# A change to a kernel

A Trainium2 kernel in raw Bass for eight cores. Each change is traced through the code before it is run; then its result is given, and at the end why.

## The inputs

From the reference program:

~~~python
kernel_name = 'mk_seq_preln_d1_jaxref_1024_4d04ab'
def setup_inputs(seed: int = 0):
    np.random.seed(seed)
    _w = jnp.asarray
    def _L0_attn_setup():
        import jax, jax.numpy as jnp
        import numpy as np
        B, S, D = (2, 2048, 1024)
        H = 16
        DH = D // H
        key = jax.random.key(seed)
        k1, k2, k3, k4 = jax.random.split(key, 4)
        scale = 0.02
        x = jax.random.normal(k1, (B, S, D), dtype=jnp.float32)
        W_query = jax.random.normal(k2, (D, D), dtype=jnp.float32) * scale
        W_key = jax.random.normal(k3, (D, D), dtype=jnp.float32) * scale
        W_value = jax.random.normal(k4, (D, D), dtype=jnp.float32) * scale
        return {'x': x, 'W_query': W_query, 'W_key': W_key, 'W_value': W_value}
    _L0_attn_in = _L0_attn_setup()
    def _L0_ffn_setup():
        import jax, jax.numpy as jnp
        import numpy as np
        B, S, D_MODEL, D_HIDDEN = (4, 2048, 1024, 4096)
        def act_quant(x):
            scale = 127.0 / jnp.clip(jnp.max(jnp.abs(x), axis=-1, keepdims=True), 1e-05)
            return jnp.clip(jnp.round(x * scale), -128, 127) / scale
        def weight_quant(w):
            scale = 1.0 / jnp.clip(jnp.mean(jnp.abs(w)), 1e-05)
            return jnp.clip(jnp.round(w * scale), -1, 1) / scale
        def bit_linear(x, w):
            xq = x + jax.lax.stop_gradient(act_quant(x) - x)
            wq = w + jax.lax.stop_gradient(weight_quant(w) - w)
            return jnp.einsum('bsd,hd->bsh', xq, wq)
        def depthwise_conv1d(x_bcl, w, b):
            y = jax.lax.conv_general_dilated(x_bcl, w, window_strides=(1,), padding=[(1, 1)], dimension_numbers=('NCH', 'OIH', 'NCH'), feature_group_count=x_bcl.shape[1])
            return y + b[None, :, None]
        key = jax.random.key(seed)
        ks = jax.random.split(key, 5)
        lim1 = 1.0 / np.sqrt(D_MODEL)
        lim2 = 1.0 / np.sqrt(D_HIDDEN)
        limc = 1.0 / np.sqrt(3.0)
        return {'x': jax.random.normal(ks[0], (B, S, D_MODEL), dtype=jnp.float32), 'w1': jax.random.uniform(ks[1], (D_HIDDEN, D_MODEL), jnp.float32, -lim1, lim1), 'conv_w': jax.random.uniform(ks[2], (D_HIDDEN, 1, 3), jnp.float32, -limc, limc), 'conv_b': jax.random.uniform(ks[3], (D_HIDDEN,), jnp.float32, -limc, limc), 'w2': jax.random.uniform(ks[4], (D_MODEL, D_HIDDEN), jnp.float32, -lim2, lim2)}
    _L0_ffn_in = _L0_ffn_setup()
    _d = {
        "L0_attn_x": _L0_attn_in["x"],
        "L0_attn_W_query": _L0_attn_in["W_query"],
        "L0_attn_W_key": _L0_attn_in["W_key"],
        "L0_attn_W_value": _L0_attn_in["W_value"],
        "L0_ffn_w1": _L0_ffn_in["w1"],
        "L0_ffn_conv_w": _L0_ffn_in["conv_w"],
        "L0_ffn_conv_b": _L0_ffn_in["conv_b"],
        "L0_ffn_w2": _L0_ffn_in["w2"],
    }
    _x0 = _d["L0_attn_x"]
    _d["L0_attn_x"] = jax.random.normal(jax.random.fold_in(jax.random.key(seed), 1), (8, 2048, 1024), dtype=_x0.dtype)
    del _x0
    return _d
~~~

## The kernel

This version passes the check below. Parts that the changes do not touch are left out, as marked.

~~~python
from contextlib import ExitStack
import numpy as np
import concourse.bass as bass
import concourse.mybir as mybir
from concourse.bass_utils import run_bass_kernel_spmd
F32 = mybir.dt.float32
BF16 = mybir.dt.bfloat16
F16 = mybir.dt.float16
F8 = mybir.dt.float8e4
I16 = mybir.dt.int16
AF = mybir.ActivationFunctionType
ALU = mybir.AluOpType
AX = mybir.AxisListType
S = 2048
# ... lines 15 to 20 left out
GRP = 256
# ... lines 22 to 25 left out
NP = 8
# ... lines 27 to 29 left out
    at = {"full": ((0, kc, 512),), "a": ((0, 4 * t, 512),),
          "b": ((0, 4 * t + 1, 384), (384, 4 * t + 3, 128)),
          "c": ((256, 4 * t + 2, 256),)}[kind]
# ... lines 33 to 40 left out
UNITS = [(t, i) + u for t in range(4) for i, u in enumerate(units_of(t))]
UN = len(UNITS)
NU = NP * UN
FIRST = [n for n, (t, i, kind, at) in enumerate(UNITS) if i == 0]
LAST = FIRST[1:] + [UN]
def unit_of(u):
    hp, s = divmod(u, UN)
    return (hp,) + UNITS[s]
def masked_before(u):
    hp, s = divmod(u, UN)
# ... lines 51 to 56 stand in the diff
            if value_slot(u) == slot]
def build_program():
    nc = bass.Bass("TRN2", target_bir_lowering=False)
    x_h = nc.dram_tensor("x", [S, D], F32, kind="ExternalInput").ap()
    wqk_h = nc.dram_tensor("wqk", [NP, 2, 128, D], F32, kind="ExternalInput").ap()
# ... lines 62 to 77 left out
    with es:
        def sem(name):
            return es.enter_context(nc.semaphore(name))
        def sb(name, shape, dt, at=es):
            return at.enter_context(nc.sbuf_tensor(name, shape, dt))
        def ps(name, shape, dt, at=es):
# ... lines 84 to 90 left out
        d_wb = [sem("d_wb0"), sem("d_wb1")]
# ... lines 92 to 110 left out
        v_q = sem("v_q")
        a_k = sem("a_k")
# ... lines 113 to 119 stand in the diff
        t_pv = sem("t_pv")
# ... lines 121 to 126 stand in the diff
        v_eps2 = sem("v_eps2")
        a_rstd2 = sem("a_rstd2")
# ... lines 129 to 151 left out
        a_own = sem("a_own")
# ... lines 153 to 158 left out
        smalls = sb("smalls", [128, 96], F32)
# ... lines 160 to 174 left out
        wbuf = sb("wbuf", [128, 2 * 2048], F32, esA)
# ... lines 176 to 179 left out
        qn = sb("qn", [128, 8], F32, esA)
        kn = sb("kn", [128, 8], F32, esA)
        kmin = sb("kmin", [128, 8], F32, esA)
        nbias = sb("nbias", [128, 8], F32, esA)
# ... lines 184 to 221 left out
        psD = ps("psD", [128, 512], F32, esB)
        psM = [ps(f"psM{i}", [128, 512], F32, esB) for i in range(4)]
# ... lines 224 to 241 stand in the diff
            return t8s[:, (i % 2) * 2048:(i % 2 + 1) * 2048]
        def x1_tile(st):
# ... lines 244 to 254 left out
        def tokens(e, st):
            if st < 5:
                e.wait_ge(g_x1, 4 * (NP - 1) + st // 4 + 1)
# ... lines 258 to 277 left out
        MAXED = (1, 2)
        LASTQ = 8 * (NGRP - 1)
# ... lines 280 to 286 stand in the diff
        def x1_spilled(e):
            for t in range(4):
                e.wait_ge(d_x1s[t], 16)
        @block.sync
        def _(e):
# ... lines 292 to 294 left out
            def load_wv(n):
                e.dma_start(
                    out=wv_quarter(n).rearrange("p (c d) -> p c d", d=D),
                    in_=wv_h[256 * n:256 * (n + 1), :]
                    .rearrange("(c p) d -> p c d", p=128)
# ... lines 300 to 306 stand in the diff
                else:
                    src = w1q_h[i // 2, :, 2048 * (i % 2):2048 * (i % 2 + 1)]
                e.dma_start(out=wbuf_slot(k), in_=src).then_inc(d_wb[k % 2], 16)
# ... lines 310 to 321 left out
            e.dma_start(out=onesf[:], in_=onesf_h[:]).then_inc(d_const, 16)
            e.dma_start(out=negm[:], in_=negm_h[:]).then_inc(d_const, 16)
# ... lines 324 to 330 stand in the diff
                    dst = t2scr[:, 2048 * (i - 16):2048 * (i - 15)]
                e.dma_start(out=dst, in_=t8s_slot(i)).then_inc(d_wo[i % 2], 16)
# ... lines 333 to 339 left out
            for k in range(NSTEP):
# ... lines 341 to 343 left out
                if k == 63:
                    e.wait_ge(t_sc, UN * (NP - 1))
                    e.dma_start(out=convw[:], in_=convw_h[:]).then_inc(d_conv, 16)
                    e.dma_start(out=convb[:], in_=convb_h[:]).then_inc(d_conv, 16)
                if k == 62:
                    e.wait_ge(t_qk, 8 * NP)
                    e.wait_ge(t_nrm, 8 * NP)
# ... lines 351 to 410 left out
        def _(e):
# ... lines 412 to 423 left out
            def square(c, w):
# ... lines 425 to 427 left out
                if w == 0:
                    e.wait_ge(v_q, c + 1)
                    src = q_chunk(c)
                else:
                    e.wait_ge(a_k, c + 1)
# ... lines 433 to 438 stand in the diff
                sl = pt_unit(u).rearrange("p (h w) -> p h w", w=512)
                for n, (x0, kc, width) in enumerate(at):
                    part = sl[:, :, x0:x0 + 128]
                    inst = e.tensor_tensor(
                        part, part,
                        maskt[:].unsqueeze(1).to_broadcast([128, 2, 128]),
                        ALU.mult)
                inst.then_inc(g_mask, 1)
            def add_ctx(hp, t):
                it = 4 * hp + t
                e.wait_ge(v_epi, it + 1)
                xsl = x1[:, 4 * t * D:(4 * t + 4) * D].rearrange(
                    "p (m d) -> p m d", d=D)
                for m in range(4):
                    xm = xsl[:, m, 128 * hp:128 * (hp + 1)]
                    inst = e.tensor_tensor(
                        xm, xm, ctx[:, 512 * (it % 2) + 128 * m:
                                    512 * (it % 2) + 128 * (m + 1)], ALU.add)
                inst.then_inc(g_x1, 1)
            def spill_x1(t):
                e.wait_ge(g_x1, 4 * (NP - 1) + t + 1)
# ... lines 460 to 464 left out
            def round_first(st):
                e.wait_ge(v_lnc, 1)
                e.wait_ge(g_x1, 4 * (NP - 1) + 1)
                e.wait_ge(t_sc, UN * (NP - 1))
                e.wait_ge(t_nrm, 8 * NP)
                if st >= 1:
                    e.wait_ge(g_xqs, st)
                e.tensor_scalar(xqf[:, (st % 2) * D:(st % 2 + 1) * D],
                                x1_tile(st), lcol(0, 8, 3)[:, st:st + 1],
                                lcol(0, 9, 3)[:, st:st + 1],
                                ALU.mult, ALU.add).then_inc(g_xqf, 1)
            def place_xqs(st):
                i = 0 if st < 3 else (st - 1) // 2
                j = st if st < 3 else (st - 1) % 2
                if st < 3:
                    e.wait_ge(g_xqf, st + 1)
                else:
                    e.wait_ge(a_xqf, st - 2)
                if st >= 2:
                    e.wait_ge(t_xqtr, st - 1)
                e.tensor_scalar(xqs[:, (st % 2) * D:(st % 2 + 1) * D],
                                xqf[:, (st % 2) * D:(st % 2 + 1) * D],
                                lcol(i, 10, 3)[:, j:j + 1],
                                lcol(i, 11, 3)[:, j:j + 1],
                                ALU.mult, ALU.add).then_inc(g_xqs, 1)
            def place_guards():
                e.wait_ge(t_qk, 8 * NP)
# ... lines 492 to 511 left out
            load_wqk(1, 0)
            square(0, 0)
# ... lines 514 to 519 stand in the diff
            load_wqk(2, 0)
# ... lines 521 to 532 stand in the diff
                    square(4 * (hp + 1) + s // 9, 1)
                for t in range(4):
                    if s == (8, 15, 25, 4)[t]:
                        if t < 3 and hp < NP:
# ... lines 537 to 539 left out
                        if t < 3 and hp == NP - 1:
                            spill_x1(t)
                        if t == 3 and hp == NP:
# ... lines 543 to 551 stand in the diff
                if hp < NP - 2 and s == 28:
                    cast_wqk(hp + 2, 1)
                    if hp + 3 < NP:
                        load_wqk(hp + 3, 0)
            attention_over(e)
            def add_taps(q):
                for j in range(4):
# ... lines 559 to 561 left out
                    e.tensor_tensor(hs_quad(q)[:, part], hs_quad(q)[:, part],
                                    tb_quad(q)[:, part],
                                    ALU.add).then_inc(g_add, 1)
            def scale_h(q):
                at = (q // 8 % 2) * GRP
                e.wait_ge(a_srow, q // 8 + 1)
                for j in range(4):
                    part = hs_quad(q)[:, GRP * j:GRP * (j + 1)]
                    inst = e.tensor_tensor(part, part, srow[:, at:at + GRP],
                                           ALU.mult)
                inst.then_inc(g_mul, 1)
            for G in range(NGRP + 1):
                for b in range(8):
                    if G < NGRP and 8 * G + b != 8 * NGRP - 1:
                        add_taps(8 * G + b)
                    if b == TAKEN[G > 0] + 1 and G < 7:
                        place_xqs(2 * G + 3)
                    if b == TAKEN[G > 0] + 2 and G < 6:
                        place_xqs(2 * G + 4)
# ... lines 581 to 588 left out
        def _(e):
            def turn_ln(st):
# ... lines 591 to 593 left out
                for c in range(8):
                    at = (st % 2) * D + 128 * c
                    inst = e.transpose(psTr[st % 2][:, 128 * c:128 * (c + 1)],
                                       lnst[:, at:at + 128], idbf[:])
                inst.then_inc(t_lntr, 1)
            def values(st):
                e.wait_ge(v_lnT, st + 1)
                e.wait_ge(a_wv, 4)
                e.wait_ge(g_wv, 4)
                for nh in range(2):
                    n = 2 * st + nh
                    if n >= 3:
                        m = n - 3
                        if m % 2 == 0:
                            e.wait_ge(v_v, m // 2 + 1)
                        else:
                            e.wait_ge(a_v, m // 2 + 1)
                    for kc in range(8):
                        inst = e.matmul(
                            psV[n % 3][:],
                            ln1T[:, S * kc + 128 * st:S * kc + 128 * (st + 1)],
                            Wvb[:, D * kc + 512 * nh:D * kc + 512 * (nh + 1)],
                            start=(kc == 0), stop=(kc == 7))
                    inst.then_inc(t_v, 1)
            def project(c, w, part, parts, bank):
                hp = c // 4
                if part == 0:
                    e.wait_ge(g_wqk, 2 * hp + w + 1)
                    if w == 0 and 1 <= c <= 4:
                        e.wait_ge(v_q, c)
                    if w == 1 and 1 <= c <= 3:
                        e.wait_ge(a_k, c)
                    if w == 0 and c >= 5:
                        e.wait_ge(v_nrm, 2 * c - 1)
                    if w == 1 and c >= 4:
                        e.wait_ge(v_nrm, 2 * c)
                each = 8 // parts
                for kc in range(each * part, each * (part + 1)):
                    at = ((hp % 2) * 2 + w) * D + 128 * kc
                    x0 = S * kc + 512 * (c % 4)
                    inst = e.matmul(bank[:], wqkb[:, at:at + 128],
                                    ln1T[:, x0:x0 + 512],
                                    start=(kc == 0), stop=(kc == 7))
                if part == parts - 1:
                    inst.then_inc(t_qk, 1)
            def norms(c, w):
                e.wait_ge(g_sq, 2 * c + w + 1)
                if c <= 3 and 2 * c + w >= 1:
                    e.wait_ge(v_nrm, 2 * c + w)
                if c >= 4 and w == 0:
# ... lines 644 to 657 stand in the diff
            def scores(u):
                hp, t, i, kind, at = unit_of(u)
                qk = (qkE, qkO)[hp % 2]
                if u >= 2:
                    e.wait_ge(a_exp, u - 1)
                bP = psS[u % 2]
                masked = hp >= PM and kind != "full"
                for x0, kc, n in at:
                    k0 = S + 128 * kc
                    q0 = 512 * (t + 1) - n
                    for h in range(2):
                        inst = e.matmul(bP[:, 512 * h + x0:512 * h + x0 + n],
# ... lines 670 to 674 left out
                if masked:
                    for x0, kc, n in at:
                        for h in range(2):
                            inst = e.matmul(
# ... lines 679 to 681 left out
                inst.then_inc(t_sc, 1)
            def context(u):
# ... lines 684 to 688 left out
                else:
                    e.wait_ge(a_exp, u + 1)
                for h in range(2):
                    for x0, kc, n in at:
                        v0 = (kc * H + 2 * hp + h) * VW
                        for k in range(n // 128):
                            m = 4 - n // 128 + k
                            p0 = 512 * h + x0 + 128 * k
                            inst = e.matmul(
# ... lines 698 to 700 left out
                                stop=(u % UN == LAST[t] - 1 and m == 3),
                                skip_group_check=True)
                inst.then_inc(t_pv, 1)
            def filler(s):
                if s == 0:
                    e.wait_ge(v_nrm, 8 * NP - 1)
                if s == 9:
                    e.wait_ge(v_nrm, 8 * NP)
                e.matmul((psQK, psN)[s >= 9][:], idbf[:], vaug[:, 0:512],
                         start=True, stop=True, skip_group_check=True)
            def transpose_xq(st):
                e.wait_ge(g_xqs, st + 1)
                if st >= 5:
                    e.wait_ge(a_srow, (st - 3) // 2)
                if st == 0:
                    e.wait_ge(v_nrm, 8 * NP)
                if 1 <= st <= 3:
                    e.wait_ge(v_xqT, st)
                if st >= 4:
                    e.wait_ge(a_xqT, st - 3)
                for c in range(8):
                    at = (st % 2) * D + 128 * c
                    inst = e.transpose(psTb[:, 128 * c:128 * (c + 1)],
                                       xqs[:, at:at + 128], idbf[:])
                inst.then_inc(t_xqtr, 1)
# ... lines 726 to 728 left out
            for st in range(NT):
                values(st)
# ... lines 731 to 745 left out
            e.wait_ge(v_q, 4)
            e.wait_ge(a_k, 4)
            for slot in range(NU + 6):
                hp, s = divmod(slot, UN)
                i, k = divmod(s, 9)
                c = 4 * (hp + 1) + i
                if slot < NU:
                    if s in FIRST:
                        e.wait_ge(v_q, 4 * hp + FIRST.index(s) + 1)
                        e.wait_ge(a_k, 4 * hp + FIRST.index(s) + 1)
                    scores(slot)
                for u in units_valued_in(slot):
# ... lines 758 to 776 stand in the diff
                if q % 8 == 0:
                    e.wait_ge(v_xqT, 3)
                    if q >= 8:
                        e.wait_ge(a_xqT, min(2 * (q // 8), NT - 3))
                for j in range(4):
# ... lines 782 to 785 left out
                    for kc in range(8):
                        at = (q % 3) * 4096 + 512 * kc + 128 * j
                        x0 = (S + 2) * kc + GRP * (q // 8)
                        inst = e.matmul(psM[j][:, 0:GRP + 2],
# ... lines 790 to 792 left out
                    inst.then_inc(t_mm1, 1)
            def second(g, b):
# ... lines 795 to 802 left out
                for kc in range(16 * half, 16 * half + 16):
                    at = GRP * kc + 128 * m
                    inst = e.matmul(psO[n][:], hq_of(g)[:, at:at + 128],
# ... lines 806 to 808 left out
                if half == 1:
                    inst.then_inc(t_mm2, 1)
# ... lines 811 to 841 left out
        def _(e):
            own = 0
            def norm1(st):
                nonlocal own
                a = 8 * (st % 4)
                e.wait_ge(v_eps, st + 1)
                e.activation(out=lnA[:, a + 4:a + 5], in_=lnA[:, a + 2:a + 3],
                             func=AF.Ln).then_inc(a_own, 1)
                own += 1
                e.wait_ge(a_own, own)
                e.activation(out=lnA[:, a + 5:a + 6], in_=lnA[:, a + 4:a + 5],
                             func=AF.Exp, scale=-0.5).then_inc(a_own, 1)
                own += 1
                e.wait_ge(a_own, own)
                e.activation(out=lnA[:, a + 6:a + 7], in_=lnA[:, a + 3:a + 4],
                             func=AF.Identity,
                             scale=lnA[:, a + 5:a + 6]).then_inc(a_own, 1)
                own += 1
                e.wait_ge(a_own, own)
                if st >= 2:
                    e.wait_ge(t_lntr, st - 1)
                e.activation(out=lnst[:, (st % 2) * D:(st % 2 + 1) * D],
                             in_=x1_tile(st), func=AF.Identity,
                             scale=lnA[:, a + 5:a + 6],
                             bias=lnA[:, a + 6:a + 7]).then_inc(a_ln, 1)
            def cast_wv(n):
                e.wait_ge(d_wv[n], 16)
# ... lines 869 to 874 stand in the diff
                at = (st * H + 8) * VW
# ... lines 876 to 880 left out
            def rstd2(i):
                nonlocal own
                n = len(batch(i))
                e.wait_ge(v_eps2, i + 1)
                e.activation(out=lcol(i, 5, n), in_=lcol(i, 4, n),
                             func=AF.Ln).then_inc(a_own, 1)
                own += 1
                e.wait_ge(a_own, own)
                e.activation(out=lcol(i, 6, n), in_=lcol(i, 5, n), func=AF.Exp,
                             scale=-0.5).then_inc(a_rstd2, 1)
            def round_xq(i, j):
# ... lines 892 to 896 left out
                e.activation(out=xqf[:, (st % 2) * D:(st % 2 + 1) * D],
                             in_=xs, func=AF.Identity, scale=lcol(i, 8, 3)[:, j:j + 1],
                             bias=lcol(i, 9, 3)[:, j:j + 1]).then_inc(a_xqf, 1)
            def place_xqT(st):
                e.wait_ge(t_xqtr, st + 1)
                e.activation(
                    out=xqT[:].rearrange("p (c s) -> p c s", s=S + 2)[
                        :, :, 1 + 128 * st:1 + 128 * (st + 1)],
                    in_=psTb[:].rearrange("p (c w) -> p c w", w=128),
                    func=AF.Identity).then_inc(a_xqT, 1)
# ... lines 907 to 910 left out
            def exponent(u):
# ... lines 912 to 918 stand in the diff
                e.activation(
# ... lines 920 to 923 left out
                    func=AF.Exp, scale=0.125,
                    bias=nbias[:, it % 8:it % 8 + 1]).then_inc(a_exp, 1)
# ... lines 926 to 933 left out
            for st in range(NT):
                place_v(st)
                if st + 3 < NT:
# ... lines 937 to 951 stand in the diff
            def taps(q):
# ... lines 953 to 956 left out
                for j in range(4):
                    hh = 4 * (q % 8) + j
                    e.wait_ge(t_mm1, 4 * q + j + 1)
                    e.activation(out=hs_quad(q)[:, GRP * j:GRP * (j + 1)],
                                 in_=psM[j][:, 2:GRP + 2], func=AF.Identity,
                                 scale=convw[:, 3 * hh + 2:3 * hh + 3],
                                 bias=convb[:, hh:hh + 1])
                    e.activation(out=tb_quad(q)[:, GRP * j:GRP * (j + 1)],
                                 in_=psM[j][:, 0:GRP], func=AF.Identity,
                                 scale=convw[:, 3 * hh:3 * hh + 1]
# ... lines 967 to 978 left out
            for G in range(NGRP + 1):
                for b in range(8):
                    if b == TAKEN[G > 0] + 3 and G < 7:
                        place_xqT(2 * G + 3)
                    if b == TAKEN[G > 0] + 4 and G < 6:
                        place_xqT(2 * G + 4)
# ... lines 985 to 997 left out
        def _(e):
            own = 0
            def done(inst):
                nonlocal own
                inst.then_inc(v_own, 1)
                own += 1
            def settled():
                e.wait_ge(v_own, own)
            def moments(st):
# ... lines 1007 to 1011 left out
                done(e.bn_stats(bn[:, 6:12], xs[:, 512:1024]))
                settled()
                if st >= 4:
                    e.wait_ge(a_ln, st - 3)
                done(e.bn_aggr(lnA[:, a:a + 2], bn))
                settled()
# ... lines 1018 to 1036 left out
            def place_q(c):
                e.wait_ge(t_qk, 2 * c + 1)
                e.tensor_copy(q_chunk(c), psQK[:]).then_inc(v_q, 1)
            def largest_norm(c, w):
                e.wait_ge(t_nrm, 2 * c + w + 1)
                bank = psQK if c >= 4 and w == 0 else psN
# ... lines 1043 to 1073 stand in the diff
                pv = psPV[:].rearrange("p (h w) -> p h w", w=512)[
                    :, :, 0:4 * VW].rearrange("p h (m v) -> p h m v", v=VW)
                e.wait_ge(t_pv, last + 1)
                if it >= 1:
                    e.wait_ge(v_epi, it)
                done(e.reciprocal(recb[:].rearrange("p (h m) -> p h m", m=4),
                                  pv[:, :, :, DH]))
                settled()
                if it >= 2:
                    e.wait_ge(g_x1, it - 1)
                cx = ctx[:, 512 * (it % 2):512 * (it % 2 + 1)].rearrange(
                    "p (m h d) -> p h m d", h=2, d=DH)
                e.tensor_tensor(
# ... lines 1087 to 1089 left out
                    ALU.mult).then_inc(v_epi, 1)
            def weight_half(k, n):
                wsl = wbuf_slot(k)[:, 1024 * n:1024 * (n + 1)]
                if n == 0:
                    wbuf_landed(e, k)
                if k < 32:
                    at = 32 + 2 * k + n
                    inst = e.tensor_reduce(smalls[:, at:at + 1], wsl, AX.X,
                                           ALU.add, apply_absolute_value=True)
                    if n == 1:
                        inst.then_inc(v_ws, 1)
                    return
                i = k - 32
# ... lines 1103 to 1109 stand in the diff
                if n == 0 and i >= 2:
                    e.wait_ge(d_wo[i % 2], 16 * (i // 2))
                inst = e.tensor_scalar(t8s_slot(i)[:, part], t1s[:, part], 1.0,
                                       None, ALU.min, saturate=False)
# ... lines 1114 to 1120 stand in the diff
                                smalls[:, 32 + 32 * f:64 + 32 * f], AX.X,
                                ALU.add).then_inc(v_fin, 1)
            def mean_weight(f):
                scol = 8 + 2 * f
                e.wait_ge(t_fin, f + 1)
                done(e.tensor_scalar(smalls[:, scol + 1:scol + 2], psQK[:, 0:1],
                                     1.0 / float(D * HID), 1e-5, ALU.mult,
                                     ALU.max))
                settled()
                e.reciprocal(smalls[:, scol:scol + 1],
                             smalls[:, scol + 1:scol + 2]).then_inc(v_fin, 1)
            def place_xqT(st):
                e.wait_ge(t_xqtr, st + 1)
                e.tensor_copy(
                    xqT[:].rearrange("p (c s) -> p c s", s=S + 2)[
                        :, :, 1 + 128 * st:1 + 128 * (st + 1)],
                    psTb[:].rearrange("p (c w) -> p c w", w=128)
                ).then_inc(v_xqT, 1)
            def moments2(i, j):
                xs = tokens(e, batch(i)[j])
                e.bn_stats(bn6b[:, 12 * j:12 * j + 6], xs[:, 0:512])
                done(e.bn_stats(bn6b[:, 12 * j + 6:12 * j + 12], xs[:, 512:1024]))
                settled()
                mv = lnc[:, 48 * (i % 2) + 2 * j:48 * (i % 2) + 2 * j + 2]
                done(e.bn_aggr(mv, bn6b[:, 12 * j:12 * j + 12]))
            def largest(i, j):
                xs = tokens(e, batch(i)[j])
                done(e.tensor_reduce(pcol(i, 2, 3)[:, j:j + 1], xs, AX.X,
                                     ALU.max))
            def smallest(i, j):
                xs = tokens(e, batch(i)[j])
                done(e.tensor_reduce(pcol(i, 3, 3)[:, j:j + 1], xs, AX.X,
                                     ALU.max, negate=True))
# ... lines 1154 to 1161 left out
            def variance(i):
                n = len(batch(i))
                settled()
                e.tensor_scalar_add(lcol(i, 4, n), var_of(i, n),
                                    1e-5).then_inc(v_eps2, 1)
            def factors(i):
                n = len(batch(i))
                settled()
                e.tensor_tensor(pcol(i, 12, n), pcol(i, 2, n), mean_of(i, n),
                                ALU.subtract)
                done(e.tensor_tensor(lcol(i, 13, n), pcol(i, 3, n),
                                     mean_of(i, n), ALU.add))
                settled()
                done(e.tensor_tensor(pcol(i, 7, n), pcol(i, 12, n),
                                     lcol(i, 13, n), ALU.max))
                settled()
                e.wait_ge(a_rstd2, i + 1)
                done(e.tensor_tensor(pcol(i, 14, n), pcol(i, 7, n),
                                     lcol(i, 6, n), ALU.mult))
                settled()
                done(e.tensor_scalar_max(pcol(i, 14, n), pcol(i, 14, n), 1e-5))
                settled()
                e.reciprocal(pcol(i, 12, n), pcol(i, 14, n))
                done(e.tensor_scalar(pcol(i, 15, n), pcol(i, 14, n),
                                     1.0 / 127.0, smalls[:, 9:10], ALU.mult,
                                     ALU.mult))
                settled()
                e.tensor_copy(lcol(i, 10, n), pcol(i, 15, n))
                done(e.scalar_tensor_tensor(lcol(i, 8, n), pcol(i, 12, n), 127.0,
                                            lcol(i, 6, n), ALU.mult, ALU.mult))
                settled()
                e.tensor_scalar_mul(lcol(i, 11, n), pcol(i, 15, n), -1536.0)
                done(e.scalar_tensor_tensor(pcol(i, 13, n), mean_of(i, n), -1.0,
                                            lcol(i, 8, n), ALU.mult, ALU.mult))
                settled()
                e.tensor_scalar_add(lcol(i, 9, n), pcol(i, 13, n),
                                    1536.0).then_inc(v_lnc, 1)
            e.memset(smalls[:, 7:8], 1536.0)
# ... lines 1200 to 1205 left out
            for st in range(NT):
# ... lines 1207 to 1212 left out
                if st % 4 == 3:
                    place_q(c)
                if st in (7, 11, 15):
# ... lines 1216 to 1222 stand in the diff
            for slot in range(NU + 8):
                hp, s = divmod(slot, UN)
                i, k = divmod(s, 9)
# ... lines 1226 to 1276 stand in the diff
            attention_over(e)
            e.wait_ge(d_conv, 32)
            def taps(q, js):
                for j in js:
                    hh = 4 * (q % 8) + j
                    sl = hs_quad(q)[:, GRP * j:GRP * (j + 1)]
                    e.wait_ge(a_tB, 4 * q + j + 1)
                    e.scalar_tensor_tensor(
                        sl, psM[j][:, 1:GRP + 1],
                        convw[:, 3 * hh + 1:3 * hh + 2], sl, ALU.mult,
                        ALU.add).then_inc(v_tap, 1)
            def widen_max(q):
# ... lines 1289 to 1298 left out
                else:
                    e.wait_ge(v_max, q)
                    done(e.tensor_reduce(psD[:, 0:GRP], rows, AX.X, ALU.max,
                                         apply_absolute_value=True))
                    settled()
                    e.tensor_tensor(top, psD[:, 0:GRP], top, ALU.max
                                    ).then_inc(v_max, 1)
            def token_scale(g):
                at = 480 + 4 * (g % 2)
                top, bound = psD[:, at:at + 2], psD[:, at + 2:at + 4]
                e.wait_ge(t_amx, g + 1)
                done(e.tensor_reduce(
                    top, psNb[:, 0:256].rearrange("p (m k) -> p m k", k=128),
                    AX.X, ALU.max))
                settled()
                done(e.tensor_scalar_max(bound, top, 1e-5))
                settled()
                done(e.reciprocal(amc[:, 8:10], bound))
                settled()
                e.tensor_scalar(dg[:, 0:128], psD[:, 256:384], amc[:, 8:9],
                                127.0, ALU.mult, ALU.mult)
                e.tensor_scalar(dg[:, 128:256], psD[:, 256:384], amc[:, 9:10],
                                127.0, ALU.mult, ALU.mult).then_inc(v_dg, 1)
                dq = 2 * (g % 4)
                e.tensor_scalar(amc[:, dq:dq + 2], bound, 1.0 / 127.0,
                                smalls[:, 11:12], ALU.mult,
                                ALU.mult).then_inc(v_deq, 1)
            def scale_last(q):
                e.wait_ge(a_srow, NGRP)
                quad = hs_quad(q).rearrange("p (j s) -> p j s", s=GRP)
                done(e.tensor_tensor(
                    quad, quad, psNb[:, 256:512].unsqueeze(1).to_broadcast(
                        [128, 4, GRP]), ALU.mult))
            def round_h(q):
                g, b = divmod(q, 8)
# ... lines 1334 to 1337 left out
                else:
                    settled()
# ... lines 1340 to 1343 left out
                e.tensor_scalar(hq_of(g)[:, QD * b:QD * (b + 1)], hs_quad(q),
                                MAGIC, -MAGIC, ALU.add, ALU.add
                                ).then_inc(v_hq, 1)
            def add_out(o):
                u, n = divmod(o, 2)
                g, m = divmod(u, 2)
# ... lines 1350 to 1354 left out
                e.scalar_tensor_tensor(xsl, psO[n][:], amc[:, dq:dq + 1], xsl,
                                       ALU.mult, ALU.add).then_inc(v_epi2, 1)
# ... lines 1357 to 1457 left out
~~~

## The check

Each version is built for the chip and then run in the instruction-level simulator with its race detector on. The run must end, and the outputs must be finite and agree with the reference within bounds. A version can fail by a data race, a semaphore race, a deadlock, NaN or inf, wrong values, a read of memory that it has not written, or a refusal by the build. The simulator fills memory that was never written with NaN and refuses most reads of bytes that still belong to an earlier tile.

## Change 1, to the kernel above

~~~diff
--- before.py
+++ after.py
@@ -51,6 +51,8 @@
     return 12 * hp + sum(kind != "full" for t, i, kind, at in UNITS[:s])
 def value_slot(u):
     hp, t, i, kind, at = unit_of(u)
+    if t == 1:
+        return u - i + 6 + i // 2
     return u - i + 5 + i // 2 if i < 4 else u + 3
 def units_valued_in(slot):
     return [u for u in range(max(0, slot - 5), min(NU, slot - 2))
@@ -113,7 +115,6 @@
         g_sq = sem("g_sq")
         t_nrm = sem("t_nrm")
         v_nrm = sem("v_nrm")
-        v_bias = sem("v_bias")
         t_sc = sem("t_sc")
         a_exp = sem("a_exp")
         g_mask = sem("g_mask")
@@ -121,6 +122,11 @@
         v_epi = sem("v_epi")
         g_x1 = sem("g_x1")
         v_ws = sem("v_ws")
+        a_ws = sem("a_ws")
+        g_own = sem("g_own")
+        g_prod = sem("g_prod")
+        a_c = sem("a_c")
+        g_bias = sem("g_bias")
         v_fin = sem("v_fin")
         t_fin = sem("t_fin")
         g_guard = sem("g_guard")
@@ -224,18 +230,25 @@
         psO = [ps(f"psO{i}", [128, 512], F32, esB) for i in range(2)]
         esB.close()
         block = es.enter_context(nc.Block())
-        BEFORE = {7: 0, 9: 1, 12: 2, 13: 3, 14: 4, 15: 5}
+        BEFORE = {7: 1, 9: 3, 12: 6, 13: 8, 14: 10, 15: 12}
+        ASIDE = {6: 0, 8: 2, 10: 4, 11: 5, 12: 7, 13: 9, 14: 11, 15: 13}
+        NASIDE = len(ASIDE)
         HALVES = []
         for hp in range(NP - 1):
-            HALVES += [UN * hp + h for h in (0, 5, 9, 9, 14, 14, 14, 18, 18, 24,
-                                             24, 27, 27, 32, 32, 32)]
-        HALVES += [UN * 7 + h for h in (8, 8, 22, 22)]
+            HALVES += [UN * hp + h for h in (0, 1, 5, 8, 9, 14, 17, 18, 19, 26,
+                                             27, 28, 32, 33)]
+        HALVES += [UN * 7 + h for h in (5, 8)]
         NSTEP = 64
         MAGIC = 12582912.0
         def wbuf_slot(n):
             return wbuf[:, (n % 2) * 2048:(n % 2 + 1) * 2048]
         def wbuf_landed(e, n):
             e.wait_ge(d_wb[n % 2], 16 * (n // 2 + 1))
+        def stepped(e, k):
+            if k in ASIDE.values():
+                e.wait_ge(a_ws, sum(n <= k for n in ASIDE.values()))
+            else:
+                e.wait_ge(v_ws, k + 1 - sum(n < k for n in ASIDE.values()))
         def wv_quarter(n):
             return wvst[:, 2 * n * D:2 * (n + 1) * D]
         def t8s_slot(i):
@@ -280,7 +293,7 @@
         def attention_over(e):
             e.wait_ge(t_pv, NU)
             e.wait_ge(a_exp, NU)
-            e.wait_ge(v_ws, NSTEP)
+            e.wait_ge(v_ws, NSTEP - NASIDE)
             e.wait_ge(v_fin, 4)
             e.wait_ge(d_wo[0], 16 * 16)
             e.wait_ge(d_wo[1], 16 * 16)
@@ -300,7 +313,7 @@
                 ).then_inc(d_wv[n], 16)
             def load_w(k):
                 if k >= 2:
-                    e.wait_ge(v_ws, k - 1)
+                    stepped(e, k - 2)
                 i = k % 16
                 if k // 16 in (1, 3):
                     src = w2p_h[:, 2048 * i:2048 * (i + 1)]
@@ -324,7 +337,7 @@
             for st in range(4, NT):
                 load_x(st)
             def store_t(i):
-                e.wait_ge(v_ws, 33 + i)
+                stepped(e, 32 + i)
                 if i < 16:
                     dst = t1scr[i // 2, :, 2048 * (i % 2):2048 * (i % 2 + 1)]
                 else:
@@ -433,6 +446,33 @@
                     src = k_chunk(c)
                 e.tensor_tensor(sqb[:, at:at + 512], src, src,
                                 ALU.mult).then_inc(g_sq, 1)
+            own = 0
+            def norm_product(c):
+                nonlocal own
+                t = c % 4
+                at = c % 8
+                e.wait_ge(v_nrm, 2 * c + 2)
+                if c >= 8:
+                    e.wait_ge(a_c, (c - 8) // 2 + 1)
+                prod, low = smalls[:, 16 + at:17 + at], kn[:, at:at + 1]
+                if t == 0:
+                    e.tensor_tensor(prod, low, qn[:, at:at + 1], ALU.mult
+                                    ).then_inc(g_prod, 1)
+                else:
+                    before = (kn if t == 1 else kmin)[:, at - 1:at]
+                    e.wait_ge(g_own, own)
+                    e.tensor_scalar(kmin[:, at:at + 1], low, before, None,
+                                    ALU.min).then_inc(g_own, 1)
+                    own += 1
+                    e.tensor_scalar(prod, low, before, qn[:, at:at + 1],
+                                    ALU.min, ALU.mult).then_inc(g_prod, 1)
+            def place_bias(d):
+                e.wait_ge(a_c, d + 1)
+                if d >= 4:
+                    e.wait_ge(a_exp, UN * (d // 2 - 2) + LAST[2 * (d % 2) + 1])
+                at = 2 * (d % 4)
+                e.tensor_scalar(nbias[:, at:at + 2], smalls[:, 26:28], -4.0,
+                                -80.0, ALU.mult, ALU.max).then_inc(g_bias, 1)
             def mask_unit(u):
                 hp, t, i, kind, at = unit_of(u)
                 e.wait_ge(a_exp, u + 1)
@@ -514,6 +554,7 @@
             square(0, 1)
             cast_wqk(1, 0)
             load_wqk(1, 1)
+            norm_product(0)
             square(1, 0)
             square(1, 1)
             cast_wqk(1, 1)
@@ -521,12 +562,23 @@
             for c in (2, 3):
                 square(c, 0)
                 square(c, 1)
+                if c == 2:
+                    norm_product(1)
+            place_bias(0)
             e.wait_ge(d_const, 80)
             for slot in range(NU + 8):
                 hp, s = divmod(slot, UN)
                 if 1 <= slot <= NU:
                     if unit_of(slot - 1)[3] != "full" and slot <= PM * UN:
                         mask_unit(slot - 1)
+                if slot == 2:
+                    norm_product(2)
+                if s % 9 == 3 and 3 <= 4 * (hp + 1) + s // 9 - 1 < 4 * NP:
+                    norm_product(4 * (hp + 1) + s // 9 - 1)
+                if s == 6 and hp < NP:
+                    place_bias(2 * hp + 1)
+                if s == 26 and hp < NP - 1:
+                    place_bias(2 * hp + 2)
                 if hp < NP - 1 and s % 9 == 5:
                     square(4 * (hp + 1) + s // 9, 0)
                 if hp < NP - 1 and s % 9 == 8:
@@ -543,9 +595,9 @@
                             spill_x1(3)
                 if hp == NP - 1 and s == 6:
                     place_guards()
-                if hp == NP - 1 and s in (21, 22, 24):
-                    round_first((21, 22, 24).index(s))
-                    place_xqs((21, 22, 24).index(s))
+                if hp == NP - 1 and s in (25, 26, 28):
+                    round_first((25, 26, 28).index(s))
+                    place_xqs((25, 26, 28).index(s))
                 if hp < NP - 2 and s == 10:
                     cast_wqk(hp + 2, 0)
                     load_wqk(hp + 2, 1)
@@ -644,14 +696,14 @@
                     e.wait_ge(v_q, c + 1)
                 if c >= 4 and w == 1:
                     e.wait_ge(a_k, c + 1)
-                if (c, w) in ((15, 0), (23, 0)):
-                    e.wait_ge(v_fin, 2 if c == 15 else 4)
+                if (c, w) in ((11, 0), (19, 0)):
+                    e.wait_ge(v_fin, 2 if c == 11 else 4)
                 bank = psQK if c >= 4 and w == 0 else psN
                 at = 1024 * w + 512 * (c % 2)
                 e.matmul(bank[:], part32[:], sqb[:, at:at + 512], start=True,
                          stop=True).then_inc(t_nrm, 1)
             def weight_sum(f):
-                e.wait_ge(v_q, 16 if f == 0 else 24)
+                e.wait_ge(v_q, 12 if f == 0 else 20)
                 e.wait_ge(v_fin, 2 * f + 1)
                 e.matmul(psQK[:, 0:1], onesf[:], smalls[:, 30:31],
                          start=True, stop=True).then_inc(t_fin, 1)
@@ -758,19 +810,19 @@
                     context(u)
                 if slot == 1:
                     norms(3, 0)
-                if k == 3 and 3 <= c - 1 < 4 * NP:
+                if k == 2 and 3 <= c - 1 < 4 * NP:
                     norms(c - 1, 1)
                 if hp < NP - 1:
                     if k < 8:
                         project(c, k // 4, k % 4, 4, (psQK, psN)[k // 4])
-                    if (hp, s) in ((2, 33), (4, 33)):
-                        weight_sum(hp // 2 - 1)
-                    if k == 8:
+                    if (hp, s) in ((1, 32), (3, 32)):
+                        weight_sum(hp // 2)
+                    if k == 7:
                         norms(c, 0)
                 if hp == NP - 1:
                     filler(s)
-                    if s in (25, 28, 31):
-                        transpose_xq((s - 25) // 3)
+                    if s in (29, 32, 35):
+                        transpose_xq((s - 29) // 3)
             e.wait_ge(a_exp, NU)
             def first(q):
                 e.wait_ge(d_w1[q % 3], 16 * (q // 3 + 1))
@@ -869,6 +921,26 @@
                 e.activation(out=Wvb[:, 2 * n * D:(2 * n + 1) * D],
                              in_=wvst[:, 2 * n * D:(2 * n + 1) * D],
                              func=AF.Identity).then_inc(a_wv, 1)
+            def weight_sums(k):
+                wbuf_landed(e, k)
+                for n in range(2):
+                    wsl = wbuf_slot(k)[:, 1024 * n:1024 * (n + 1)]
+                    at = 32 + 2 * k + n
+                    inst = e.activation(out=wsl, in_=wsl, func=AF.Abs,
+                                        accum_out=smalls[:, at:at + 1])
+                inst.then_inc(a_ws, 1)
+            def bound_root(d):
+                nonlocal own
+                at = 16 + 2 * (d % 4)
+                e.wait_ge(g_prod, 2 * (d + 1))
+                e.activation(out=smalls[:, 24:26], in_=smalls[:, at:at + 2],
+                             func=AF.Ln).then_inc(a_own, 1)
+                own += 1
+                e.wait_ge(a_own, own)
+                if d >= 1:
+                    e.wait_ge(g_bias, d)
+                e.activation(out=smalls[:, 26:28], in_=smalls[:, 24:26],
+                             func=AF.Exp, scale=0.5).then_inc(a_c, 1)
             def place_v(st):
                 n = 2 * st + 1
                 e.wait_ge(t_v, n + 1)
@@ -912,7 +984,7 @@
                 hp, t, i, kind, at = unit_of(u)
                 it = 4 * hp + t
                 if i == 0:
-                    e.wait_ge(v_bias, it + 1)
+                    e.wait_ge(g_bias, it // 2 + 1)
                 if u >= RP:
                     e.wait_ge(t_pv, u - RP + 1)
                 e.wait_ge(t_sc, u + 1)
@@ -937,15 +1009,23 @@
                     norm1(st + 3)
                 if st % 4 == 3:
                     place_k(st // 4, psK)
+                if st in ASIDE:
+                    weight_sums(ASIDE[st])
+                if st == 15:
+                    bound_root(0)
             for slot in range(NU):
                 hp, s = divmod(slot, UN)
                 exponent(slot)
                 if hp < NP - 1 and s % 9 == 7:
                     place_k(4 * (hp + 1) + s // 9, psN)
+                if s == 4:
+                    bound_root(2 * hp + 1)
+                if s == 24 and hp < NP - 1:
+                    bound_root(2 * hp + 2)
                 if hp == NP - 1:
-                    if s == 18:
+                    if s == 22:
                         rstd2(0)
-                    if s == 32:
+                    if s == 34:
                         rstd2(1)
             attention_over(e)
             e.wait_ge(d_conv, 32)
@@ -1043,31 +1123,6 @@
                 to = (qn, kn)[w][:, c % 8:c % 8 + 1]
                 e.tensor_reduce(to, bank[:], AX.X, ALU.max, negate=True
                                 ).then_inc(v_nrm, 1)
-            def place_bias(c):
-                hp, t = divmod(c, 4)
-                at = c % 8
-                low = kn[:, at:at + 1]
-                e.wait_ge(v_nrm, 2 * c + 2)
-                if t >= 1:
-                    low = kmin[:, at:at + 1]
-                    before = (kn if t == 1 else kmin)[:, at - 1:at]
-                    done(e.tensor_tensor(low, kn[:, at:at + 1], before, ALU.min))
-                    settled()
-                q = qn[:, at:at + 1]
-                total, inv, prod, bound = (
-                    smalls[:, 16 + n:17 + n] for n in range(4))
-                e.tensor_scalar(prod, low, q, 4.0, ALU.mult, ALU.mult)
-                done(e.tensor_scalar(total, low, q, -1e-20, ALU.add, ALU.min))
-                settled()
-                done(e.reciprocal(inv, total))
-                settled()
-                done(e.scalar_tensor_tensor(bound, prod, inv, total, ALU.mult,
-                                            ALU.add))
-                settled()
-                if hp >= 2:
-                    e.wait_ge(a_exp, UN * (hp - 2) + LAST[t])
-                e.tensor_scalar_max(nbias[:, at:at + 1], bound, -80.0
-                                    ).then_inc(v_bias, 1)
             def normalize_ctx(it):
                 hp, t = divmod(it, 4)
                 last = UN * hp + LAST[t] - 1
@@ -1103,7 +1158,7 @@
                 scol = 8 if i < 16 else 10
                 part = slice(1024 * n, 1024 * (n + 1))
                 if n == 0 and i >= 1:
-                    e.wait_ge(v_ws, k)
+                    stepped(e, k - 1)
                 done(e.tensor_scalar(t1s[:, part], wsl, smalls[:, scol:scol + 1],
                                      -1.0, ALU.mult, ALU.max))
                 settled()
@@ -1114,7 +1169,8 @@
                 if n == 1:
                     inst.then_inc(v_ws, 1)
             def sum_columns(f):
-                e.wait_ge(v_ws, 16 * (f + 1))
+                stepped(e, 16 * f + 15)
+                e.wait_ge(a_ws, NASIDE)
                 if f == 1:
                     e.wait_ge(t_fin, 1)
                 e.tensor_reduce(smalls[:, 30:31],
@@ -1216,7 +1272,6 @@
                     largest_norm((st - 7) // 4, 0)
                 if st in (8, 12):
                     largest_norm((st - 8) // 4, 1)
-                    place_bias((st - 8) // 4)
                 if st in BEFORE:
                     weight_half(BEFORE[st], 0)
                     weight_half(BEFORE[st], 1)
@@ -1226,51 +1281,50 @@
                 c = 4 * (hp + 1) + i
                 if slot == 0:
                     largest_norm(2, 1)
-                    place_bias(2)
                 if slot == 1:
                     largest_norm(3, 0)
                 if s == 3 and hp >= 1:
                     normalize_ctx(4 * hp - 1)
-                if k == 3 and 3 <= c - 1 < 4 * NP:
-                    largest_norm(c - 1, 1)
-                    place_bias(c - 1)
-                if hp < NP - 1 and k == 4:
-                    place_q(c)
                 if s == 7 and hp < NP:
                     normalize_ctx(4 * hp)
                 if s == 13:
                     normalize_ctx(4 * hp + 1)
                 if s == 24:
                     normalize_ctx(4 * hp + 2)
-                if (hp, s) in ((2, 31), (4, 31)):
-                    sum_columns(hp // 2 - 1)
-                if (hp, s) in ((2, 33), (4, 33)):
-                    mean_weight(hp // 2 - 1)
-                if hp < NP - 1 and k == 8:
+                if k == 2 and 3 <= c - 1 < 4 * NP:
+                    largest_norm(c - 1, 1)
+                if hp < NP - 1 and k == 4:
+                    place_q(c)
+                if (hp, s) in ((1, 31), (3, 31)):
+                    sum_columns(hp // 2)
+                if (hp, s) in ((1, 33), (3, 33)):
+                    mean_weight(hp // 2)
+                if hp < NP - 1 and k == 7:
                     largest_norm(c, 0)
                 if hp == NP - 1:
-                    if s in (9, 12, 15):
-                        moments2(0, (s - 9) // 3)
-                    if s in (10, 13, 16):
-                        largest(0, (s - 10) // 3)
-                    if s in (11, 14, 17):
-                        smallest(0, (s - 11) // 3)
-                    if s == 17:
+                    if s in (9, 14, 18):
+                        moments2(0, (9, 14, 18).index(s))
+                    if s in (10, 15, 19):
+                        largest(0, (10, 15, 19).index(s))
+                    if s in (11, 17, 21):
+                        smallest(0, (11, 17, 21).index(s))
+                    if s == 21:
                         variance(0)
-                    if s == 20:
+                    if s == 25:
                         factors(0)
-                    if s in (25, 28):
-                        moments2(1, (s - 25) // 3)
-                    if s in (26, 29):
-                        largest(1, (s - 26) // 3)
-                    if s in (27, 30):
-                        smallest(1, (s - 27) // 3)
-                    if s == 30:
+                    if s in (26, 31):
+                        moments2(1, (26, 31).index(s))
+                    if s in (27, 32):
+                        largest(1, (27, 32).index(s))
+                    if s in (28, 33):
+                        smallest(1, (28, 33).index(s))
+                    if s == 33:
                         variance(1)
-                    if s == 34:
-                        factors(1)
-                    if s in (26, 29, 32):
-                        place_xqT((s - 26) // 3)
+                    if s in (30, 33):
+                        place_xqT((s - 30) // 3)
+                if slot == NU:
+                    place_xqT(2)
+                    factors(1)
                 for h in range(HALVES.count(slot)):
                     n = HALVES.index(slot) + h
                     weight_half(6 + n // 2, n % 2)
~~~

### Trace

1. The hunks, in order.
- `value_slot`: a new branch for `t == 1` gives `u - i + 6 + i // 2`. `units_valued_in` is context and does not change.
- Semaphores: `v_bias` goes; `a_ws`, `g_own`, `g_prod`, `a_c`, `g_bias` come.
- `BEFORE`, `ASIDE`, `NASIDE`, `HALVES`, `stepped`: 14 of the 64 weight steps are given new places.
- `attention_over`, `load_w`, `store_t`: the `v_ws` waits are rewritten.
- GpSimd: `norm_product`, `place_bias` on `smalls`, `kmin`, `nbias`; `round_first`/`place_xqs` move later.
- TensorE: `norms`, `weight_sum`, `transpose_xq` slots move.
- ScalarE: `weight_sums` (Abs with `accum_out`) and `bound_root`; `exponent` waits on `g_bias`.
- VectorE: the old `place_bias` goes; calls are re-slotted.

2. Sizes. `for t in range(4)` with groups of nine slots and `s` up to 35 suggests UN = 36. `masked_before` counts 12 non-full units per `hp`, three per `t`; with 4t full units each `t` has 4t+3 units: 3, 7, 11, 15, sum 36. FIRST = [0, 3, 10, 21], LAST = [3, 10, 21, 36], NU = 288.

3. `value_slot` for t = 1, hp = 0: `u - i` = 3 for u = 3..9, i = 0..6.
- Old: 8, 8, 9, 9, then u+3: 10, 11, 12.
- New: 9, 9, 10, 10, 11, 11, 12.

Is each unit found by the window that issues it? `range(max(0, slot - 5), min(NU, slot - 2))` holds u = slot-5 to slot-3.
- u = 4, slot 9: window 4..6, found.
- u = 5, slot 10: window 5..7, found. u = 6, slot 10: found.
- u = 7 and u = 8, slot 11: window 6..8, found.
- u = 9, slot 12: window 7..9, found.
- u = 3, slot 9: window 4..6, not found. Slot 8 has window 3..5, but `value_slot(3) == 8` is false now.

So u = 3 is in no list. The first unit of t = 1 has distance 6 from its slot while the window reaches back 5. The same holds at u = 39, 75, ..., 255, eight units in all. This does not depend on how kinds are ordered inside `units_of`: `i` comes from `enumerate`, and i = 0 exists for t = 1.

4. Consequence for `t_pv`. The only printed increment is `inst.then_inc(t_pv, 1)` at the end of `context(u)`, called from `for u in units_valued_in(slot)`. The loop `for slot in range(NU + 6)` issues 288 - 8 = 280 contexts. Waits:
- `attention_over`: `e.wait_ge(t_pv, NU)` needs 288, on several engines.
- `normalize_ctx(1)`: last = 9, `e.wait_ge(t_pv, last + 1)` needs 10. Contexts 0..2 and 4..9 give 9. The tenth comes from context(10), at slot 15 (t = 2, i = 0: u + 5).

Could the tail make up the eight? PE's slot loop ends at NU + 5 and no second caller is printed. The total stays at 280, so the wait for 288 cannot be met.

5. Does it stop earlier? Context(10) starts the next accumulation in psPV, which `normalize_ctx(1)` reads and then signals by `v_epi`. A wait of context(10) on `v_epi` >= 2 would close a cycle in the first head pair: VectorE waits for the tenth context, TensorE for VectorE. Lines 684 to 688 of `context` are left out, so that cycle cannot be established from print. The final wait needs no such line.

6. Does the missing first unit raise a race first? If a left-out line holds the `v_epi` wait only for the first unit of each t, context(4) at slot 9 would write psPV with nothing holding it behind `normalize_ctx(0)`, which VectorE issues at s = 7. PE's slot 9 does reach `v_nrm` 9 in `project(5, 0, ...)`, and `largest_norm(4, 0)` is after `normalize_ctx(0)` on VectorE, but `project` stands after the contexts in the slot. So the order depends on lines 684 to 688. The possibility is real and would be a data race on psPV; it is not shown by printed code. The `start` flag of the context matmuls is left out too, so wrong sums for t = 1 are likewise only likely.

7. P-tile ring. `exponent` waits `t_pv >= u - RP + 1`. With the count one short, n increments imply at least n contexts issued in unit order, so a reuse is later than needed, not earlier. No overwrite follows; the shortage can only stall.

8. Weight steps. `BEFORE` takes 1, 3, 6, 8, 10, 12 and `ASIDE` takes 0, 2, 4, 5, 7, 9, 11, 13: NASIDE = 8, so fourteen steps precede attention. But `weight_half(6 + n // 2, n % 2)` in the slot loop begins at k = 6 if the list has no offset. HALVES holds 14 × 7 + 2 = 100 entries, so 50 steps. Before: 16 × 7 + 4 = 116, 58 steps, 6 + 58 = 64. Now 50 + 14 = 64 needs a start of 14, yet the line `n = HALVES.index(slot) + h` with `6 + n // 2` is context in the diff.

9. Check of step 8. The final hunk ends at `weight_half(6 + n // 2, n % 2)` with no sign, so the start is 6: steps 6..55 run on VectorE, with 6, 8, 10 and 12 already done and 7, 9, 11 and 13 done by ScalarE; 56..63 never run. `v_ws` total is 6 + 50 = 56 = NSTEP - NASIDE, so that total would be met by count alone. But order is broken: `wbuf_landed(6)` passes on stale landing counts, and `store_t(31)` calls `stepped(e, 63)`: v_ws >= 64 - 8 = 56. The counts are met early relative to the steps they stand for. Slot 0 redoing step 6 while the sync engine refills `wbuf` is a further hazard: `load_w(16)` waits `stepped(14)`, v_ws >= 15 - 8 = 7, which the repeated step 6 satisfies, so `wbuf_slot(16)` (half 0) can be reloaded although step 14 has not read it. `load_w(14)` waits for step 12, v_ws >= 13 - 7 = 6, met before attention, so the load of 14 into half 0 is free to write while `weight_half(6)` waits only `d_wb[0] >= 64`, long met. That read of half 0 against the DMA of step 14 is unordered: a data race near slot 0.

10. Weighing that race. `wbuf_slot(6)` is half 0. Load 14 writes half 0, `then_inc(d_wb[0])` reaching 128; `weight_half(6, 0)` on VectorE waits for 64 only. Load 14 starts once `v_ws` is 6, after BEFORE[15] on VectorE, and nothing orders its writes before the slot 0 read. This is met at the first trips, ahead of the stuck `t_pv` count.

11. The rest. `bound_root(0)` needs `g_prod` 2, from norm_product(0) and (1), before the loops; `place_bias(0)` waits `a_c` 1; columns 16..27 and 30 of `smalls` are distinct from weight sums at 32 + 2k. `kn` is negated, so the product of two negatives is positive for Ln. These close.

12. Forecast. Two certain faults: eight contexts never issue, so `t_pv` stops short and the kernel hangs; and the slot loop restarts at step 6, reading `wbuf` half 0 while load 14 writes it. The second comes first in the run, at slot 0, and is unordered on every schedule. The race is therefore expected to be reported first, with the hang close behind as the alternative.

Verdict before the run: it fails with a data race (chance of passing: 2 in 100).

### Result

The version failed with a data race.

~~~text
RaceCondition: Single-core race (core 0)
WRITE(wbuf) without proper synchronization with prior op READ(wbuf) which is DVE instruction #136, but this WRITE is only synchronized with DVE instructions through #134. The current op is SDMA packets on HWDGE queue of SP (qSPDynamicHW) engines 0,1,2,3,4,5,6,7,8,9,10,11,12,13,14,15 (#40 on engine 0).
Prior Instruction I-13930 : DVE TensorReduce out=[dt.float32@smalls_set+44:[[96, 128], [1, 1]]] in=[dt.float32@wbuf_set:[[4096, 128], [1, 1024]]] op=AluOpType.add axis=AxisListType.X apply_absolute_value=True 
Current Instruction I-99 :  SP DMACopy out=[dt.float32@wbuf_set:[[4096, 128], [1, 2048]]] in=[dt.float32@w1q_set+3670016:[[4096, 128], [1, 2048]]] queue=qSPDynamicHW mode=Copy oob_is_err=True cce_op=AluOpType.bypass single_packet=False ant_dge_precooked=True  update:S[d_wb0]+=16
~~~

## Trying a fix

Steps 9 and 10 found it: load 14 is the `wbuf` WRITE (#40), and DVE #136 is the repeated step 6 (`smalls` column 44). The slot loop must begin at step 14. Step 3's separate fault, unit 3 outside the window, needs `units_valued_in` to reach six slots back.

~~~diff
--- before.py
+++ after.py
@@ -56,5 +56,5 @@
     return u - i + 5 + i // 2 if i < 4 else u + 3
 def units_valued_in(slot):
-    return [u for u in range(max(0, slot - 5), min(NU, slot - 2))
+    return [u for u in range(max(0, slot - 6), min(NU, slot - 2))
             if value_slot(u) == slot]
 def build_program():
@@ -1328,5 +1328,5 @@
                 for h in range(HALVES.count(slot)):
                     n = HALVES.index(slot) + h
-                    weight_half(6 + n // 2, n % 2)
+                    weight_half(14 + n // 2, n % 2)
             attention_over(e)
             e.wait_ge(d_conv, 32)
~~~

The 100 halves now cover steps 14 to 63, so `v_ws` counts the steps that `stepped` names, and load 16 waits for step 14. All 288 contexts issue, in unit order. Context 3 now runs after `scores(9)`, which needs RP of at least 5; RP is left out, as are the sync loop's lines around step 62, whose step now falls in the seventh head pair. Either could deadlock, but both are likely sound. Chance of passing: 82 in 100.

The patched version passed the check.

The pass confirms the patched program; the patched version was not run on a chip. The patch cures both faults: each weight step runs once, and all contexts issue. It gives up no part of the change; unit 3 keeps its later slot. Neither hunk was tested alone, so the window edit rests on the count in step 4. The forecast's doubts about RP and the sync loop concerned left-out lines; the run showed no deadlock.

## Why change 1 failed

The rule comes from the code: a `wbuf` half may be reloaded once `v_ws` (`a_ws` for a step in `ASIDE`) shows its last reader done, which holds for `v_ws` only if VectorE runs each of its steps once and in order. Earlier, `BEFORE` ended at step 5, so a loop start of 6 was right.

The second rule: the window must reach back as far as the largest distance that `value_slot` gives. That was 5 before the change.

A chip would be harmed too (not tried): nothing orders load 14 against that read, and with eight contexts missing the wait for `t_pv` of NU is never met. The loop as written also leaves out steps 56 to 63.

The trace in hindsight. The forecast of the trace was right, and steps 9 and 10 decided it. Step 1 is too narrow in "14 of the 64 weight steps are given new places": the new `HALVES` changes the slots of the steps left to the loop as well. The result settles the doubt about the slot-loop start.

The second fault, of steps 3 and 4, is in the code. The hang was not run; the patched version lacks the fault, since `slot - 6` lets u = 3 in. Step 2 rests on left-out `units_of`; steps 5 and 6 leave `context`'s hidden lines open, and the results do not settle them.

To carry over. When a change moves work steps into a prologue, recount where the remaining loop starts as well as how many steps it runs: a total that still matches the semaphore target can hide repeated steps, whose buffer reads nothing orders against the reload.
